# A change to a kernel

A Trainium2 kernel in Tile for eight cores. Each change is traced through the code before it is run; then its result is given, and at the end why.

## The inputs

From the reference program:

~~~python
kernel_name = 'mk_xattn_ffn_d1_seqx_r4_b8bc81'
~~~

The reference program's inputs, by name, type and shape, before any split over the cores:

~~~text
x: bfloat16 [8, 112, 1024]
ctx_4096: bfloat16 [8, 375, 1024]
L0_xattn_Wq: bfloat16 [1024, 4096]
L0_xattn_Wk: bfloat16 [1024, 512]
L0_xattn_Wv: bfloat16 [1024, 512]
L0_xattn_Wo: bfloat16 [4096, 1024]
L0_ffn_gate_w: bfloat16 [1024, 8]
L0_ffn_up_w: bfloat16 [1024, 2048]
L0_ffn_down_w: bfloat16 [2048, 1024]
L0_ffn_fc1_w: bfloat16 [1024, 512]
L0_ffn_fc2_w: bfloat16 [512, 1024]
L0_ffn_expert_w: bfloat16 [512, 512]
L0_ffn_ln_gamma: bfloat16 [1024]
L0_ffn_ln_beta: bfloat16 [1024]
~~~

## The kernel

This version passes the check below.

~~~python
import contextlib
import ml_dtypes
import numpy as np
import concourse.bass as bass
import concourse.tile as tile
from concourse import mybir
from concourse.libnrt import (
    PhysicalAddress,
    TRN2_NUM_CORES_PER_NODE,
    get_dma_mask_from_physical,
    logical_to_physical_core_id,
)
from concourse.kernels.custom_comms.operand import DstId, remote_transfer
BF = mybir.dt.bfloat16
F32 = mybir.dt.float32
ACTF = mybir.ActivationFunctionType
ALU = mybir.AluOpType
AX = mybir.AxisListType
D = 1024
NT = 112
NC_ = 375
KV = NT + NC_
KVP = 512
H2 = NT // 2
EPS = 1e-5
XPAD = 384
LAP = XPAD - NC_
CN = (128, 128, 128, KV - XPAD)
NDT = 20
def input_shard_spec():
    pair = ("core_a", "core_b")
    return {
        "x": (pair, None, None),
        "ctx_4096": (pair, None, None),
        "L0_xattn_Wq": (None, "hbm"),
        "L0_xattn_Wk": (None, "hbm"),
        "L0_xattn_Wv": (None, "hbm"),
        "L0_xattn_Wo": ("hbm", None),
    }
def _arm_info(arm):
    rank = arm.logical % 8
    first = arm.logical - rank
    phys = [
        logical_to_physical_core_id(
            (first + r) % TRN2_NUM_CORES_PER_NODE, arm.node_id_4, trn_type="TRN2"
        )
        for r in range(8)
    ]
    return rank, phys
def _engines(ps, pd, n=16):
    mask = get_dma_mask_from_physical(ps, pd)
    mine = [e for e in range(16) if mask >> e & 1][:n]
    return sum(1 << e for e in mine), len(mine)
def kernel(tc, ins, outs):
    nc = tc.nc
    x_in, ctx_in = ins["x"], ins["ctx_4096"]
    wq_in, wk_in, wv_in, wo_in = (ins["L0_xattn_" + n] for n in ("Wq", "Wk", "Wv", "Wo"))
    f = {n: ins["L0_ffn_" + n] for n in ("gate_w", "up_w", "down_w", "fc1_w", "fc2_w", "expert_w", "ln_gamma", "ln_beta")}
    out = outs[0]
    ET = mybir.EngineType
    ident_d = nc.inline_tensor(np.eye(128).astype(ml_dtypes.bfloat16), name="ident_table")
    nc.scalar.preload_act_table_set("natural_log_exp_and_others")
    with (
        tc.sbuf_pool(name="w", bufs=1) as wp,
        tc.sbuf_pool(name="work", bufs=2) as sp,
        tc.psum_pool(name="psc", bufs=2) as p_sc,
        tc.psum_pool(name="ppt", bufs=2) as p_pt,
        tc.psum_pool(name="pav", bufs=1) as p_av,
        tc.psum_pool(name="pmm", bufs=3) as p_mm,
        tc.tile_pool(name="dram", bufs=1, space=bass.MemoryType.DRAM) as dp,
    ):
        def pers(name, shape, dt=BF, tag=None):
            return wp.tile(shape, dt, name=name, tag=tag or name)
        ident = pers("ident", [128, 128])
        ones = pers("ones", [128, 128])
        onesm = pers("onesm", [128, 128])
        xin = pers("xin", [NT, 2, D])
        wkv = pers("wkv", [128, 2, 8, 256], tag="WKV")
        wk, wv = wkv[:, 0], wkv[:, 1]
        wq = [pers("wq0", [128, 8, 1024], tag="W1"), pers("wq1", [128, 8, 1024], tag="W2")]
        wo = [pers("wo0", [128, 16, 512]), pers("wo1", [128, 16, 512])]
        up = [pers("up0", [128, 8, 1024]), pers("up1", [128, 8, 1024])]
        hTb = [pers("hT0", [128, 8, XPAD], tag="HT0"), pers("hT1", [128, 8, XPAD + 16])]
        ctxs = [[(0, 128), (128, 128), (256, NC_ - 256)],
                [(0, 128 - LAP), (128 - LAP, 128), (256 - LAP, 128)]]
        hT = [[h[:, :, o + a:o + a + n] for a, n in cx] for h, o, cx in zip(hTb, (0, LAP), ctxs)]
        xT = pers("xT", [128, 8, 2, NT])
        q0 = pers("q0", [128, 2, 8, NT])
        q1 = pers("q1", [128, 2, 2, 8, H2])
        kT = [pers("kT_0", [128, 2, KV]), pers("kT_1", [128, 2, KV])]
        v = [pers("v_0", [128, 4, 256]), pers("v_1", [128, 4, 256])]
        a0 = pers("a0", [128, 16, NT])
        a1 = pers("a1", [128, 2, 2, 8, H2])
        part = [pers(f"part{t}", [128, 8, H2]) for t in range(2)]
        recv = [pers(f"recv{t}", [128, 8, H2]) for t in range(2)]
        own0 = pers("own0", [128, 8, H2], F32)
        probs = [pers(f"probs{i}", [128, KVP]) for i in range(6)]
        gamma = pers("gamma", [H2, D])
        beta = pers("beta", [H2, D])
        epst = pers("epst", [128, 1], F32)
        gate = pers("gate", [128, 8, 8])
        exw = pers("exw", [128, 4, 512])
        HALVES, WHOLE = [slice(0, 512), slice(512, D)], [slice(0, D)]
        groups = [(0, 0, H2, WHOLE), (1, 0, H2, HALVES)]
        gath = [[dp.tile([8, g[2], p.stop - p.start], BF, name=f"gath{i}{j}") for j, p in enumerate(g[3])]
                for i, g in enumerate(groups)]
        dma = nc.sync.dma_start
        wkr = wk_in.rearrange("(k p) n -> p k n", p=128)
        adma = nc.scalar.dma_start
        rows = ctx_in.rearrange("b s d -> (b s) d")
        def ctx_load(b, c):
            r0 = c * 128 + b * (2 * NC_ - XPAD)
            nc.sync.dma_start_transpose(out=hTb[b][:, :, c * 128:(c + 1) * 128], in_=rows[r0:r0 + 128, :])
        ctx_load(0, 0)
        adma(out=wk, in_=wkr)
        pid = nc.sync.partition_id()
        own = (pid & 1) * H2
        oth = H2 - own
        dma(out=xin[0:H2], in_=x_in[:, bass.ds(oth, H2), :].rearrange("b s d -> s b d"))
        dma(out=xin[H2:NT], in_=x_in[:, bass.ds(own, H2), :].rearrange("b s d -> s b d"))
        ctx_load(0, 1)
        ctx_load(0, 2)
        ctx_load(1, 0)
        dma(out=ident[:], in_=ident_d[:])
        dma(out=wv, in_=wv_in.rearrange("(k p) n -> p k n", p=128))
        ctx_load(1, 1)
        ctx_load(1, 2)
        pid_a = nc.scalar.partition_id()
        wqv = wq_in.rearrange("(k p) n -> p k n", p=128)
        for i in range(4):
            dma(out=wq[0][:, :, i * 256:(i + 1) * 256], in_=wqv[:, :, i * 256:(i + 1) * 256])
        nc.vector.memset(probs[0][:], 0.0)
        nc.gpsimd.memset(epst[:], EPS)
        nc.gpsimd.memset(ones[:], 1.0)
        nc.gpsimd.memset(onesm[:], 1.0 / D)
        for t in probs[1:]:
            nc.gpsimd.memset(t[:, KV:KVP], 0.0)
        mm = nc.tensor.matmul
        def rstd_of(mv, n):
            rstd = sp.tile([n, 1], F32, name="rstd", tag="rstd")
            nc.scalar.activation(rstd[:], mv[:, 1:2], ACTF.Ln, bias=epst[0:n], scale=1.0)
            nc.scalar.activation(rstd[:], rstd[:], ACTF.Exp, scale=-0.5)
            return rstd
        def aggr(st, n):
            mv = sp.tile([n, 2], F32, name="mv", tag="mv")
            nc.vector.bn_aggr(mv[:], st[:].rearrange("p a b -> p (a b)"))
            return mv
        xn, ln1 = [], {}
        def ln1_stats(b):
            st = sp.tile([NT, 2, 6], F32, name="st", tag="bnst")
            for i in range(2):
                nc.vector.bn_stats(st[:, i, :], xin[:, b, i * 512:(i + 1) * 512])
            ln1[b] = aggr(st, NT)
        def ln1_stats_act(b):
            junk = sp.tile([NT, D], BF, name="junk", tag="xn", bufs=3)
            sums = sp.tile([NT, 2], F32, name="sums", tag="sums")
            nc.scalar.activation(junk[:], xin[:, b, :], ACTF.Copy, accum_out=sums[:, 0:1])
            nc.scalar.activation(junk[:], xin[:, b, :], ACTF.Square, accum_out=sums[:, 1:2])
            mv = sp.tile([NT, 2], F32, name="mv", tag="mv")
            sq = sp.tile([NT, 1], F32, name="msq", tag="msq")
            nc.vector.tensor_scalar(mv[:], sums[:], 1.0 / D, None, op0=ALU.mult)
            nc.vector.tensor_tensor(sq[:], mv[:, 0:1], mv[:, 0:1], op=ALU.mult)
            nc.vector.tensor_tensor(mv[:, 1:2], mv[:, 1:2], sq[:], op=ALU.subtract)
            nc.vector.tensor_scalar(mv[:, 1:2], mv[:, 1:2], 0.0, None, op0=ALU.max)
            ln1[b] = mv
        def ln1_norm(b):
            mv = ln1[b]
            rstd = rstd_of(mv, NT)
            t = sp.tile([NT, D], BF, name=f"xn{b}", tag="xn", bufs=3)
            nc.vector.tensor_scalar(t[:], xin[:, b, :], mv[:, 0:1], rstd[:], op0=ALU.subtract, op1=ALU.mult)
            xn.append(t)
        evac_turn = [0]
        early = [True]
        def evac(dst, src):
            evac_turn[0] ^= 1
            if evac_turn[0] or early[0]:
                nc.scalar.copy(dst, src)
            else:
                nc.vector.tensor_copy(dst, src)
        def x_transpose(b):
            def go():
                ps = p_mm.tile([128, 8, 128], BF, name="tps", tag="mm")
                for k in range(8):
                    nc.tensor.transpose(ps[:, k, 0:NT], xn[b][:, k * 128:(k + 1) * 128], ident[0:NT, 0:NT])
                if b == 0:
                    nc.vector.tensor_copy(xT[:, :, b, :], ps[:, :, 0:NT])
                    nc.vector.tensor_copy(hTb[0][:, :, NC_:XPAD], ps[:, :, 0:LAP])
                else:
                    nc.scalar.copy(xT[:, :, b, :], ps[:, :, 0:NT])
                    nc.scalar.copy(hTb[1][:, :, XPAD:XPAD + LAP], ps[:, :, 0:LAP])
            return go
        def k_ctx(b, c):
            def go():
                ps = p_mm.tile([128, 2, 128], F32, name="kps", tag="mm")
                a, n = ctxs[b][c]
                for h in range(2):
                    for k in range(8):
                        mm(ps[:, h, 0:n], wk[:, k, h * 128:(h + 1) * 128], hT[b][c][:, k, :], start=(k == 0), stop=(k == 7))
                evac(kT[b][:, :, a:a + n], ps[:, :, 0:n])
            return go
        def k_x(h):
            def go():
                ps = p_mm.tile([128, 2, NT], F32, name="kxps", tag="mm")
                for k in range(8):
                    mm(ps[:].rearrange("p b n -> p (b n)"), wk[:, k, h * 128:(h + 1) * 128],
                       xT[:, k].rearrange("p b n -> p (b n)"), start=(k == 0), stop=(k == 7))
                nc.vector.tensor_copy(kT[0][:, h, NC_:KV], ps[:, 0, :])
                nc.scalar.copy(kT[1][:, h, NC_:KV], ps[:, 1, :])
            return go
        def v_proj(b, c):
            def go():
                ps = p_mm.tile([128, 512], F32, name="vps", tag="mm")
                n = CN[c]
                for k in range(8):
                    if c == 3:
                        lhs = xT[:, k, b, NT - n:NT]
                    else:
                        lhs = hTb[b][:, k, b * LAP + c * 128:b * LAP + (c + 1) * 128]
                    mm(ps[0:n, 0:256], lhs, wv[:, k, :], start=(k == 0), stop=(k == 7))
                evac(v[b][0:n, c, :], ps[0:n, 0:256])
            return go
        SC = float(1.0 / np.sqrt(128.0))
        def q_proj(kv, g):
            def go():
                ps = p_mm.tile([128, 2, 2, NT], F32, name="qps", tag="mm")
                for i in range(2):
                    for k in range(8):
                        mm(ps[:, i].rearrange("p b n -> p (b n)"), wq[kv][:, k, (g + i) * 128:(g + i + 1) * 128],
                           xT[:, k].rearrange("p b n -> p (b n)"), start=(k == 0), stop=(k == 7))
                nc.vector.tensor_scalar(q0[:, kv, g:g + 2, :], ps[:, :, 0, :], SC, None, op0=ALU.mult)
                nc.scalar.mul(
                    q1[:, kv, :, g:g + 2, :].rearrange("p t g n -> p g t n"),
                    ps[:, :, 1, :].rearrange("p g (t n) -> p g t n", t=2), SC)
            return go
        def q_early(g):
            def go():
                ps = p_mm.tile([128, 2, 168], F32, name="qps", tag="mm")
                for i in range(2):
                    for k in range(8):
                        mm(ps[:, i], wq[1][:, k, (g + i) * 128:(g + i + 1) * 128],
                           xT[:, k].rearrange("p b n -> p (b n)")[:, 0:168], start=(k == 0), stop=(k == 7))
                nc.vector.tensor_scalar(q0[:, 1, g:g + 2, :], ps[:, :, 0:NT], SC, None, op0=ALU.mult)
                nc.scalar.mul(q1[:, 1, 0, g:g + 2, :], ps[:, :, NT:168], SC)
            return go
        def q_late(g):
            def go():
                ps = p_mm.tile([128, 4, H2], F32, name="qps", tag="mm")
                for i in range(4):
                    for k in range(8):
                        mm(ps[:, i], wq[1][:, k, (g + i) * 128:(g + i + 1) * 128], xT[:, k, 1, H2:NT],
                           start=(k == 0), stop=(k == 7))
                nc.scalar.mul(q1[:, 1, 1, g:g + 4, :], ps[:], SC)
            return go
        chunks = []
        for kv in range(2):
            qf = q0[:, kv].rearrange("p g n -> p (g n)")
            af = a0[:, kv * 8:(kv + 1) * 8, :].rearrange("p g n -> p (g n)")
            for j in range(7):
                chunks.append((0, kv, 128, qf[:, j * 128:(j + 1) * 128], af[:, j * 128:(j + 1) * 128]))
        for js in (range(4), range(4, 7)):
            for kv in range(2):
                qf = q1[:, kv].rearrange("p t g n -> p (t g n)")
                af = a1[:, kv].rearrange("p t g n -> p (t g n)")
                for j in js:
                    chunks.append((1, kv, 128, qf[:, j * 128:(j + 1) * 128], af[:, j * 128:(j + 1) * 128]))
        NCH = len(chunks)
        state, sums_of = {}, {}
        ris = pers("ris", [128, NCH], F32)
        def stage_s(i):
            b, kv, m, q, _ = chunks[i]
            ps = p_sc.tile([128, 512], F32, name="sps", tag="sc")
            mm(ps[0:m, 0:KV], q, kT[b][:, kv, :], start=True, stop=True)
            nm = sp.tile([128, 1], F32, name="nm", tag="nm", bufs=4)
            nc.vector.tensor_reduce(nm[0:m], ps[0:m, 0:KV], axis=AX.X, op=ALU.max, negate=True)
            pr = probs[i % 6]
            rs = sp.tile([128, 1], F32, name="rs", tag="rs", bufs=4)
            nc.scalar.activation(pr[0:m, 0:KV], ps[0:m, 0:KV], ACTF.Exp, bias=nm[0:m], scale=1.0, accum_out=rs[0:m])
            ri = ris[:, i:i + 1]
            nc.vector.reciprocal(ri[0:m], rs[0:m])
            sums_of[i] = ri
            if i < NDT:
                nc.vector.tensor_scalar(pr[:, 0:KV], pr[:, 0:KV], ri, None, op0=ALU.mult)
                pt = sp.tile([128, 4, 128], BF, name="ptd", tag="ptd", bufs=5)
                nc.sync.dma_start_transpose(out=pt[:], in_=pr[:])
                state[i] = pt
                return
            dg = sp.tile([128, 128], BF, name="dg", tag="dg", bufs=4)
            nc.vector.tensor_scalar(dg[0:m, 0:m], ident[0:m, 0:m], ri[0:m], None, op0=ALU.mult)
            state[i] = (pr, dg)
        def stage_t(i):
            b, kv, m, _, _ = chunks[i]
            pr, dg = state.pop(i)
            ps = p_pt.tile([128, 4, 128], F32, name="ptps", tag="pt")
            for c in range(4):
                mm(ps[:, c, 0:m], pr[0:m, c * 128:(c + 1) * 128], dg[0:m, 0:m], start=True, stop=True)
            pt = sp.tile([128, 4, 128], BF, name="pt", tag="pt", bufs=3)
            nc.scalar.copy(pt[:, :, 0:m], ps[:, :, 0:m])
            state[i] = pt
        def stage_v(i):
            b, kv, m, _, dst = chunks[i]
            pt = state.pop(i)
            pl, tg = (p_pt, "pt") if i < NDT - 2 and i % 3 else (p_av, "av")
            ps = pl.tile([128, 128], F32, name="avps", tag=tg)
            for c in range(4):
                n = CN[c]
                mm(ps[:, 0:m], v[b][0:n, c, kv * 128:(kv + 1) * 128], pt[0:n, c, 0:m], start=(c == 0), stop=(c == 3))
            if i < NDT:
                nc.scalar.copy(dst, ps[:, 0:m])
            else:
                nc.vector.tensor_copy(dst, ps[:, 0:m])
        wo_t = {}
        def wo_both(c):
            def go():
                if c % 4 == 0:
                    wo_t[0] = p_mm.tile([128, 4, NT], F32, name="wops", tag="mm")
                ps = wo_t[0]
                for h in range(16):
                    mm(ps[:, c % 4, :], wo[c // 4][:, h, (c % 4) * 128:(c % 4 + 1) * 128], a0[:, h, :],
                       start=(h == 0), stop=False, skip_group_check=True)
                mm(ps[:, c % 4, H2:NT], xin[:, 0, c * 128:(c + 1) * 128], ident[0:NT, H2:NT],
                   start=False, stop=True, skip_group_check=True)
                if c % 4 == 3:
                    nc.vector.tensor_copy(part[0][:, c - 3:c + 1, :], ps[:, :, 0:H2])
                    nc.scalar.copy(own0[:, c - 3:c + 1, :], ps[:, :, H2:NT])
            return go
        def wo_peer(c):
            def go():
                if c == 0:
                    wo_t[1] = p_mm.tile([128, 8, H2], F32, name="wop", tag="mm")
                ps = wo_t[1]
                for h in range(16):
                    mm(ps[:, c, :], wo[c // 4][:, h, (c % 4) * 128:(c % 4 + 1) * 128], a1[:, h // 8, 0, h % 8, :],
                       start=(h == 0), stop=(h == 15))
                if c == 7:
                    evac(part[1][:], ps[:])
            return go
        ffn = {0: {}, 1: {}}
        ffw = {}
        def wo_own(cs, hs):
            def go():
                if 2 not in wo_t:
                    wo_t[2] = p_mm.tile([128, 8, H2], F32, name="woo", tag="mm")
                ps = wo_t[2]
                for c in cs:
                    for h in hs:
                        mm(ps[:, c, :], wo[c // 4][:, h, (c % 4) * 128:(c % 4 + 1) * 128], a1[:, h // 8, 1, h % 8, :],
                           start=(h == 0 and c == 0), stop=False, skip_group_check=True)
                    if 15 in hs:
                        mm(ps[:, c, :], xin[:, 1, c * 128:(c + 1) * 128], ident[0:NT, H2:NT],
                           start=False, stop=True, skip_group_check=True)
                if 15 in hs and 7 in cs:
                    S = ffn[1]
                    S["x2"] = sp.tile([128, 8, H2], BF, name="x2", tag="x2")
                    S["sq"] = sp.tile([128, 8, H2], BF, name="sq", tag="sq")
                    nc.vector.tensor_tensor(S["x2"][:], ps[:], recv[1][:], op=ALU.add)
                    nc.vector.tensor_tensor(S["sq"][:], S["x2"][:], S["x2"][:], op=ALU.mult)
            return go
        def x2_first():
            S = ffn[0]
            S["x2"] = sp.tile([128, 8, H2], BF, name="x2", tag="x2")
            S["sq"] = sp.tile([128, 8, H2], BF, name="sq", tag="sq")
            nc.gpsimd.tensor_tensor(S["x2"][:], own0[:], recv[0][:], op=ALU.add)
            nc.vector.tensor_tensor(S["sq"][:], S["x2"][:], S["x2"][:], op=ALU.mult)
        def ln2(t):
            S = ffn[t]
            def go():
                ps = p_mm.tile([128, 2, H2], F32, name="lnps", tag="mm")
                for i, s in enumerate((S["x2"], S["sq"])):
                    for k in range(8):
                        mm(ps[:, i, :], onesm[:], s[:, k, :], start=(k == 0), stop=(k == 7))
                mean = sp.tile([128, H2], F32, name="mean", tag="mean")
                var = sp.tile([128, H2], F32, name="var", tag="var")
                yc = sp.tile([128, 8, H2], F32, name="yc", tag="yc", bufs=1)
                nc.vector.tensor_copy(mean[:], ps[:, 0, :])
                nc.vector.tensor_tensor(var[:], mean[:], mean[:], op=ALU.mult)
                nc.vector.tensor_tensor(var[:], ps[:, 1, :], var[:], op=ALU.subtract)
                nc.vector.tensor_scalar(var[:], var[:], 0.0, None, op0=ALU.max)
                nc.scalar.activation(var[:], var[:], ACTF.Ln, bias=epst[:], scale=1.0)
                nc.scalar.activation(var[:], var[:], ACTF.Exp, scale=-0.5)
                nc.vector.tensor_tensor(yc[:], S["x2"][:], mean[:].unsqueeze(1).to_broadcast([128, 8, H2]), op=ALU.subtract)
                S["yT"] = sp.tile([128, 8, H2], BF, name="yT", tag="yT")
                nc.vector.tensor_tensor(S["yT"][:], yc[:], var[:].unsqueeze(1).to_broadcast([128, 8, H2]), op=ALU.mult)
            return go
        tail = [{} for _ in groups]
        def x2_rows(gi):
            t, lo, n, _ = groups[gi]
            G = tail[gi]
            def unit(i):
                def go():
                    if "xb" not in G:
                        G["xb"] = sp.tile([n, D], BF, name="xb", tag="xn", bufs=3)
                    ps = p_sc.tile([n, 512], F32, name="x2ps", tag="sc")
                    for c in range(4):
                        mm(ps[:, c * 128:(c + 1) * 128], ffn[t]["x2"][:, i * 4 + c, lo:lo + n], ident[:], start=True, stop=True)
                    nc.vector.tensor_tensor(G["xb"][:, HALVES[i]], ps[:], beta[0:n, HALVES[i]], op=ALU.add)
                return go
            return [unit(i) for i in range(2)]
        def ffn_units(t):
            S = ffn[t]
            def gate_u():
                ps = p_mm.tile([H2, 8], F32, name="gps", tag="mm")
                for k in range(8):
                    mm(ps[:], S["yT"][:, k, :], gate[:, k, :], start=(k == 0), stop=(k == 7))
                top = sp.tile([H2, 8], F32, name="top", tag="top")
                nc.vector.max(top[:], ps[:])
                rw = sp.tile([H2, 1], F32, name="rw", tag="rw")
                nc.vector.tensor_tensor(rw[:], top[:, 0:1], top[:, 1:2], op=ALU.add)
                dg = sp.tile([H2, H2], BF, name="rwd", tag="rwd")
                nc.vector.tensor_scalar(dg[:], ident[0:H2, 0:H2], rw[:], None, op0=ALU.mult)
                S["dg"] = dg
            def fc1_u():
                ps = p_mm.tile([128, 4, H2], F32, name="f1ps", tag="mm")
                for m in range(4):
                    for k in range(8):
                        mm(ps[:, m, :], ffw["fc1"][:, k, m * 128:(m + 1) * 128], S["yT"][:, k, :], start=(k == 0), stop=(k == 7))
                z = sp.tile([128, 4, H2], BF, name="z", tag="z")
                nc.scalar.copy(z[:], ps[:])
                S["z"] = z
            hid = S["hid"] = sp.tile([128, 16, H2], BF, name="hid", tag="hid")
            def up_u(j):
                def go():
                    ps = p_mm.tile([128, 4, H2], F32, name="ups", tag="mm")
                    for m in range(4):
                        for k in range(8):
                            lo = (j % 2) * 512 + m * 128
                            mm(ps[:, m, :], up[j // 2][:, k, lo:lo + 128], S["yT"][:, k, :],
                               start=(k == 0), stop=(k == 7))
                    r = sp.tile([128, 4, H2], BF, name="relu", tag="relu")
                    nc.scalar.activation(r[:], ps[:], ACTF.Relu)
                    nc.vector.tensor_tensor(hid[:, j * 4:(j + 1) * 4, :], r[:], r[:], op=ALU.mult)
                return go
            def bc_u():
                ps = p_mm.tile([128, H2], F32, name="bcps", tag="mm")
                mm(ps[:], ones[0:H2, :], S["dg"][:], start=True, stop=True)
                bc = sp.tile([128, H2], F32, name="bc", tag="bc")
                nc.vector.tensor_copy(bc[:], ps[:])
                S["bc"] = bc
            def ex_u():
                ps = p_mm.tile([128, 4, H2], F32, name="exps", tag="mm")
                for m in range(4):
                    for k in range(4):
                        mm(ps[:, m, :], exw[:, k, m * 128:(m + 1) * 128], S["z"][:, k, :], start=(k == 0), stop=(k == 3))
                e = sp.tile([128, 4, H2], BF, name="ex", tag="ex")
                nc.vector.tensor_tensor(e[:], ps[:], S["bc"][:].unsqueeze(1).to_broadcast([128, 4, H2]), op=ALU.mult)
                S["ex"] = e
            return dict(gate=gate_u, fc1=fc1_u, up=[up_u(j) for j in range(4)], bc=bc_u, ex=ex_u)
        def tail_units(gi):
            t, lo, n, _ = groups[gi]
            S, G = ffn[t], tail[gi]
            last = gi == len(groups) - 1
            pool, tag = (p_sc, "sc") if gi == 1 else (p_pt, "pt")
            def down_u(c):
                def go(middle=None):
                    q = c // 2
                    if c % 2 == 0 or last and c == 7:
                        G["dps"] = p_mm.tile([128, 2, n], F32, name="dps", tag="mm")
                    ps = G["dps"]
                    for i in range(16):
                        if i == 8 and middle:
                            middle()
                        mm(ps[:, c % 2, :], ffw[f"down{c // 4}"][:, i, (c % 4) * 128:(c % 4 + 1) * 128], S["hid"][:, i, lo:lo + n],
                           start=(i == 0), stop=False)
                    for i in range(4):
                        mm(ps[:, c % 2, :], ffw["fc2"][:, i, c * 128:(c + 1) * 128], S["ex"][:, i, lo:lo + n], start=False, stop=(i == 3))
                    if last and c >= 6:
                        if c == 6:
                            G["sT", q] = sp.tile([128, 2, n], BF, name="sT", tag="sT", bufs=4)
                            nc.scalar.copy(G["sT", q][:, 0, :], ps[:, 0, :])
                        else:
                            nc.vector.tensor_copy(G["sT", q][:, 1, :], ps[:, 1, :])
                    elif c % 2:
                        sT = sp.tile([128, 2, n], BF, name="sT", tag="sT", bufs=4)
                        nc.scalar.copy(sT[:], ps[:])
                        G["sT", q] = sT
                return go
            if last:
                where = [(0, 512), (512, 384), (896, 128)]
            else:
                where = [(0, 512), (512, 512)]
            def back_u(j):
                c0, w = where[j]
                def go():
                    if j == 0:
                        G["st"] = sp.tile([n, len(where), 6], F32, name="fst", tag=f"fst{gi}")
                    pl, tg = (p_av, "av") if last and j == 2 else (pool, tag)
                    ps = G["fin", j] = pl.tile([n, 512], F32, name="finps", tag=tg)
                    for c in range(c0 // 128, (c0 + w) // 128):
                        mm(ps[:, c * 128 - c0:(c + 1) * 128 - c0], G["sT", c // 2][:, c % 2, :], ident[:], start=True, stop=True)
                    nc.vector.bn_stats(G["st"][:, j, :], ps[:, 0:w])
                return go
            def fin_u():
                mv = aggr(G["st"], n)
                rstd = rstd_of(mv, n)
                nmr = sp.tile([n, 1], F32, name="nmr", tag="nmr")
                u = sp.tile([n, D], BF, name="u", tag="nrm")
                r = G["res"] = sp.tile([n, D], BF, name="res", tag="res")
                if last:
                    lo, hi = HALVES
                    ngm = sp.tile([n, 1], F32, name="ngm", tag="ngm")
                    nc.vector.tensor_scalar(ngm[:], mv[:, 0:1], -1.0, None, op0=ALU.mult)
                    nc.vector.scalar_tensor_tensor(u[:, lo], G["fin", 0][:], mv[:, 0:1], gamma[0:n, lo], op0=ALU.subtract, op1=ALU.mult)
                    nc.scalar.activation(nmr[:], ngm[:], ACTF.Identity, scale=rstd[:])
                    (c1, w1), (c2, w2) = where[1:]
                    nc.scalar.activation(u[:, c1:c1 + w1], G["fin", 1][:, 0:w1], ACTF.Identity, bias=nmr[:], scale=rstd[:])
                    nc.vector.tensor_scalar(u[:, lo], u[:, lo], rstd[:], None, op0=ALU.mult)
                    nc.vector.tensor_tensor(r[:, lo], u[:, lo], G["xb"][:, lo], op=ALU.add)
                    nc.vector.tensor_scalar(u[:, c2:c2 + w2], G["fin", 2][:, 0:w2], mv[:, 0:1], rstd[:], op0=ALU.subtract, op1=ALU.mult)
                    nc.vector.tensor_tensor(u[:, hi], u[:, hi], gamma[0:n, hi], op=ALU.mult)
                    nc.vector.tensor_tensor(r[:, hi], u[:, hi], G["xb"][:, hi], op=ALU.add)
                else:
                    nc.vector.scalar_tensor_tensor(nmr[:], mv[:, 0:1], -1.0, rstd[:], op0=ALU.mult, op1=ALU.mult)
                    for i, h in enumerate(HALVES):
                        nc.scalar.activation(u[:, h], G["fin", i][:], ACTF.Identity, bias=nmr[:], scale=rstd[:])
                    for i, h in enumerate(HALVES):
                        e = nc.vector if i else nc.gpsimd
                        e.tensor_tensor(u[:, h], u[:, h], gamma[0:n, h], op=ALU.mult)
                        e.tensor_tensor(r[:, h], u[:, h], G["xb"][:, h], op=ALU.add)
            return [down_u(c) for c in range(8)], [back_u(j) for j in range(len(where))], fin_u
        GROUPS = [list(range(8))]
        POOL = [mybir.EngineType.Pool]
        NARMS = 4 * TRN2_NUM_CORES_PER_NODE
        coll = contextlib.ExitStack()
        cc = []
        def open_collective():
            cc.append(coll.enter_context(tc.collective(
                replica_groups=GROUPS, shared_outs=[r[:] for r in recv] + [g[:] for gt in gath for g in gt], sems=6)))
        def send_peer(t):
            tcc = cc[0]
            for arm in tc.SwitchCoreId(POOL, n=NARMS):
                rank, phys = _arm_info(arm)
                pd = phys[rank ^ 1]
                mask, n = _engines(phys[rank], pd)
                pa = PhysicalAddress.from_phys(pd)
                tcc.remote_dma_fused([remote_transfer(
                    dst_ids=[DstId(rid=arm.pa.rid, pnc=pa.pnc)], dma_engine_mask=mask,
                    remote_sem=tcc.sems[t].sem, src=part[t][:].rearrange("p a b -> p (a b)"),
                    dst=recv[t][:].rearrange("p a b -> p (a b)"))])
                tcc.wait_inc(tcc.sems[t], n, acquire=[recv[t][:]])
        def send_out(gi):
            tcc = cc[0]
            t, lo, n, pieces = groups[gi]
            res = tail[gi]["res"]
            for arm in tc.SwitchCoreId(POOL, n=NARMS):
                rank, phys = _arm_info(arm)
                for i, p in enumerate(pieces):
                    sem = tcc.sems[2 + gi + i]
                    if rank == 0:
                        total = sum(_engines(phys[r], phys[0])[1] for r in range(1, 8))
                        tcc.wait_inc(sem, total, acquire=[gath[gi][i][:]])
                    else:
                        mask, ne = _engines(phys[rank], phys[0])
                        pa = PhysicalAddress.from_phys(phys[0])
                        tcc.remote_dma_fused([remote_transfer(
                            dst_ids=[DstId(rid=arm.pa.rid, pnc=pa.pnc)], dma_engine_mask=mask,
                            remote_sem=sem.sem, src=res[:, p], dst=gath[gi][i][rank, :, :])])
            nc.sync.dma_start(out=out[t, lo:lo + n, :], in_=res[:])
            ov = out[:].rearrange("(k b) s d -> b k s d", b=2)
            for i, p in enumerate(pieces):
                gv = gath[gi][i][:].rearrange("(k h) s d -> h k s d", h=2)
                nc.sync.dma_start(out=ov[t, :, H2 + lo:H2 + lo + n, p], in_=gv[1], cond=(pid == 0))
                if gi == 0:
                    nc.sync.dma_start(out=ov[t, 1:4, lo:lo + n, p], in_=gv[0, 1:4], cond=(pid == 0))
                else:
                    nc.scalar.dma_start(out=ov[t, 1:4, lo:lo + n, p], in_=gv[0, 1:4], cond=(pid_a == 0))
        with tc.manual_schedule(engines={ET.PE, ET.Activation, ET.DVE, ET.SP}):
            wps = p_mm.tile([128, 512], F32, name="wps", tag="mm")
            def warm(n):
                for _ in range(n):
                    mm(wps[:], probs[0][:, 0:128], probs[0][:], start=True, stop=True)
            warm(10)
            ln1_stats(0)
            k_ctx(0, 0)()
            ln1_stats_act(1)
            ln1_norm(0)
            ln1_norm(1)
            warm(3)
            k_ctx(0, 1)()
            k_ctx(0, 2)()
            k_ctx(1, 0)()
            x_transpose(0)()
            x_transpose(1)()
            v_proj(0, 0)()
            v_proj(0, 1)()
            pieces = []
            def later(tile_, rows_, cols, src):
                def go(after=None, pool=False):
                    t, view = tile_(), src()
                    dst = t[:, rows_, cols]
                    if after is not None:
                        (nc.gpsimd if pool else nc.vector).tensor_copy(dst[0:1, 0, 0:1], after)
                    (nc.gpsimd.dma_start if pool else dma)(out=dst, in_=view)
                pieces.append(go)
            def made(name, shape, tag):
                if name not in ffw:
                    ffw[name] = pers(name, shape, tag=tag)
                return ffw[name]
            def weight(tile_, src, nk, step, col0, ncol):
                for k in range(0, nk, step):
                    later(tile_, slice(k, k + step), slice(0, ncol),
                          lambda k=k: src.rearrange("(k p) n -> p k n", p=128)[:, k:k + step, col0:col0 + ncol])
            for i in range(4):
                later(lambda: wq[1], slice(0, 8), slice(i * 256, (i + 1) * 256),
                      lambda i=i: wqv[:, :, 1024 + i * 256:1024 + (i + 1) * 256])
            for i in range(2):
                weight(lambda i=i: wo[i], wo_in, 16, 2, i * 512, 512)
            weight(lambda: made("fc1", [128, 8, 512], "HT0"), f["fc1_w"], 8, 2, 0, 512)
            weight(lambda: gate, f["gate_w"], 8, 8, 0, 8)
            for i in range(2):
                weight(lambda i=i: up[i], f["up_w"], 8, 1, i * 1024, 1024)
            weight(lambda: exw, f["expert_w"], 4, 2, 0, 512)
            weight(lambda: made("down0", [128, 16, 512], "W1"), f["down_w"], 16, 2, 0, 512)
            weight(lambda: made("fc2", [128, 4, 1024], "WKV"), f["fc2_w"], 4, 1, 0, 1024)
            for i in range(2):
                for k in (0, 8):
                    later(lambda: made("down1", [128, 16, 512], "W2"), slice(k, k + 8), slice(i * 256, (i + 1) * 256),
                          lambda i=i, k=k: f["down_w"].rearrange("(k p) n -> p k n", p=128)[:, k:k + 8, 512 + i * 256:768 + i * 256])
            for p in pieces[:4]:
                p()
            del pieces[:4]
            early[0] = False
            for h in range(2):
                k_x(h)()
            v_proj(0, 2)()
            v_proj(0, 3)()
            for g in range(0, 4, 2):
                q_proj(0, g)()
        with tc.manual_schedule(engines={ET.PE, ET.SP, ET.Pool}):
            B0 = 14
            fills = {i: [] for i in range(NCH + 3)}
            def spread(units, lo, hi):
                n = hi - lo
                for j, u in enumerate(units):
                    fills[lo + j * n // len(units)].append(u)
            f0 = ffn_units(0)
            f1 = ffn_units(1)
            spread([q_proj(0, 4), q_proj(0, 6), q_early(0), q_early(2), k_ctx(1, 1), q_early(4), k_ctx(1, 2),
                    q_early(6)] + [v_proj(1, c) for c in range(4)], 0, 18)
            fills[18] += [q_late(0)]
            spread([wo_both(c) for c in range(8)] + [q_late(4)], 19, 25)
            spread([wo_peer(c) for c in range(8)], 25, 30)
            fills[29] += [ln2(0)]
            fills[30] += [wo_own(range(4), range(13))]
            for s in range(NCH + 3):
                if s < NCH:
                    stage_s(s)
                fl = fills[s]
                for u in fl[:len(fl) // 2]:
                    u()
                if NDT <= s - 2 < NCH:
                    stage_t(s - 2)
                for u in fl[len(fl) // 2:]:
                    u()
                if 0 <= s - 5 < NDT:
                    stage_v(s - 5)
                if NDT <= s - 3 < NCH:
                    stage_v(s - 3)
                for _ in range(1 if s < NDT and s % 2 == 0 or NDT <= s < NDT + 5 else 2):
                    if s < NDT:
                        pieces.pop(0)(sums_of[s][0:1], pool=True)
                    elif s < NCH:
                        pieces.pop(0)(sums_of[s][0:1])
                    else:
                        pieces.pop(0)(chunks[s - 3][4][0:1, 0:1])
                if s == 24:
                    dma(out=gamma[:], in_=f["ln_gamma"][:].unsqueeze(0).to_broadcast([H2, D]))
                    dma(out=beta[:], in_=f["ln_beta"][:].unsqueeze(0).to_broadcast([H2, D]))
                if s == NDT + 2:
                    settled = sp.tile([128, 1], BF, name="settled", tag="settled", bufs=1)
                    nc.gpsimd.tensor_copy(settled[:], chunks[NDT - 3][4][:, 127:128])
                    open_collective()
                if s == NDT + 4:
                    send_peer(0)
                    x2_first()
                if s == 30:
                    send_peer(1)
        with tc.manual_schedule(engines={ET.PE}):
            wo_own(range(4, 8), range(13))()
            wo_own(range(8), range(13, 16))()
            f0["fc1"]()
            f0["gate"]()
            for p in pieces:
                p(ffn[1]["x2"][0:1, 0, 0:1])
            f0["up"][0]()
            f0["up"][1]()
            ln2(1)()
            for u in (f0["up"][2], f0["up"][3], f0["bc"], f0["ex"]):
                u()
            dn, bk, fin = tail_units(0)
            dn[0]()
            dn[1]()
            f1["gate"]()
            f1["fc1"]()
            f1["up"][0]()
            dn[2]()
            dn[3]()
            f1["bc"]()
            dn[4]()
            bk[0]()
            for c in range(5, 8):
                dn[c]()
            for u in x2_rows(0):
                u()
            f1["up"][1]()
            bk[1]()
            f1["up"][2]()
            f1["up"][3]()
            f1["ex"]()
            for u in x2_rows(1):
                u()
            dn, bk, fin1 = tail_units(1)
            dn[0]()
            fin()
            send_out(0)
            for c in range(1, 5):
                dn[c]()
            bk[0]()
            dn[5]()
            dn[6]()
            dn[7](middle=bk[1])
            bk[2]()
        with tc.manual_schedule(engines={ET.PE, ET.Activation, ET.DVE}):
            fin1()
        with tc.manual_schedule(engines={ET.PE}):
            send_out(1)
            coll.close()
~~~

## The check

Each version is built for the chip and then run in the instruction-level simulator with its race detector on. The run must end, and the outputs must be finite and agree with the reference within bounds. A version can fail by a data race, a semaphore race, a deadlock, NaN or inf, wrong values, a read of memory that it has not written, or a refusal by the build. The simulator fills memory that was never written with NaN and refuses most reads of bytes that still belong to an earlier tile. Tile gives a tile its slot at its first write; tiles of one tag take their slots in the order in which the code first writes them, while other ready work may be reordered; a deadlock over slots is found when the kernel is built. The race detector takes semaphore waits and drains, with what follows from them, as order. Queue order serves between TensorE's matmuls and transposes, except in the row-tile case below; on another engine it does not order a compute instruction's write after an earlier compute instruction's read, whatever the distance. It also counts as data races, when nothing orders them, two engines on one PSUM bank and 32-partition quadrant, reads included; two matmuls from different row tiles of one tiling mode into one bank and quadrant; and two Pool instructions in which different Q7 cores both read or both write the same 16 partitions, the cores being counted from each operand's start partition. A wait on an engine's compute instruction covers its earlier compute instructions. Most reads of SBUF or PSUM bytes last written under another tensor's name are refused, padding included.

## Change 1, to the kernel above

~~~diff
--- before.py
+++ after.py
@@ -26,7 +26,7 @@
 XPAD = 384
 LAP = XPAD - NC_
 CN = (128, 128, 128, KV - XPAD)
-NDT = 20
+NDT = 22
 def input_shard_spec():
     pair = ("core_a", "core_b")
     return {
@@ -304,7 +304,7 @@
             for c in range(4):
                 n = CN[c]
                 mm(ps[:, 0:m], v[b][0:n, c, kv * 128:(kv + 1) * 128], pt[0:n, c, 0:m], start=(c == 0), stop=(c == 3))
-            if i < NDT:
+            if i < NDT - 4:
                 nc.scalar.copy(dst, ps[:, 0:m])
             else:
                 nc.vector.tensor_copy(dst, ps[:, 0:m])
@@ -636,9 +636,8 @@
             spread([q_proj(0, 4), q_proj(0, 6), q_early(0), q_early(2), k_ctx(1, 1), q_early(4), k_ctx(1, 2),
                     q_early(6)] + [v_proj(1, c) for c in range(4)], 0, 18)
             fills[18] += [q_late(0)]
-            spread([wo_both(c) for c in range(8)] + [q_late(4)], 19, 25)
-            spread([wo_peer(c) for c in range(8)], 25, 30)
-            fills[29] += [ln2(0)]
+            spread([wo_both(c) for c in range(8)] + [q_late(4)], 19, 27)
+            spread([wo_peer(c) for c in range(8)], 27, 31)
             fills[30] += [wo_own(range(4), range(13))]
             for s in range(NCH + 3):
                 if s < NCH:
@@ -675,6 +674,7 @@
                     send_peer(1)
         with tc.manual_schedule(engines={ET.PE}):
             wo_own(range(4, 8), range(13))()
+            ln2(0)()
             wo_own(range(8), range(13, 16))()
             f0["fc1"]()
             f0["gate"]()
~~~

### Trace

1. The diff, hunk by hunk.
- `NDT = 22`: chunks 20 and 21 move to the DMA transpose path (tag "ptd"). It also shifts the `stage_t`/`stage_v` ranges, the choice of av/pt pool, the `settled` chunk, and the steps of `open_collective`, `send_peer(0)` and `x2_first`.
- `if i < NDT - 4`: the `stage_v` evacuation goes to ScalarE for i < 18 and to VectorE above.
- The spreads: `wo_both` plus `q_late(4)` over 19..27, `wo_peer` over 27..31; `ln2(0)` leaves fills[29].
- `ln2(0)()` comes after the second `wo_own` call, with tag "mm" and tiles mean, var, yc, yT.

2. Chunk numbering. Batch 0 gives 14 chunks, 0..13. Then `js=range(4)` gives kv0 14..17 and kv1 18..21, and `range(4,7)` gives kv0 22, 23, 24 and kv1 25, 26, 27. NCH = 28, and the loop runs s = 0..30.

3. NDT = 22 in the loop. `stage_v(s - 5)` handles 0..21 at s = 5..26. `stage_t(s - 2)` handles 22..27 at s = 24..29, and `stage_v(s - 3)` handles them at s = 25..30. At s = 25 chunks 20 and 22 are both consumed; at s = 26, 21 and 23. Each state entry exists by then: 22 is transposed at 24 and used at 25. "ptd" has 5 slots, and tile 21 needs the slot freed by `stage_v(16)` at s = 21. That matmul sits on PE and does not depend on transpose 21, so there is no cycle.

4. Is probs complete for 22..27 on the PE path? `stage_t` reads columns up to 512; columns 487..511 were zeroed by memset and `activation` writes only 0:KV. Closed by `nc.gpsimd.memset(t[:, KV:KVP], 0.0)`, and by the full memset of probs[0].

5. Evacuation hunk. VectorE reads PSUM fp32 and writes bf16 a1 in SBUF, a legal form. `settled` reads chunk 19's output at s = 24; `stage_v(19)` runs at s = 24 before that line. It closes.

6. First spread, by hand: 9 units, n = 8, position 19 + j*8//9. j = 0,1 → 19; 2 → 20; 3 → 21; 4 → 22; 5 → 23; 6 → 24; 7 → 25; 8 → 26. The last `wo_both` is at 25, so part[0] is complete before `send_peer(0)` at s = 26. `q_late(4)` lands at 26; with the old bounds it was 19 + 8*6//9 = 24.

7. Question: who reads what `q_late(4)` writes? It writes `q1[:, 1, 1, g:g + 4, :]`, that is kv 1, t 1, heads 4..7. In the flat `(t g n)` view, t = 1 starts at column 8*56 = 448, so heads 4..7 are columns 672..895. Chunk 25 (j = 4) reads 512..639: heads 1..3, written by `q_late(0)` at fills[18]. Chunk 26 (j = 5) reads 640..767, of which 672..767 are heads 4 and 5.

8. At s = 26 the loop body begins `if s < NCH: stage_s(s)`, and only afterwards `for u in fl[:len(fl) // 2]` and the second half run. fills[26] holds one unit, so `q_late(4)` runs in the second half. Thus `mm(ps[0:m, 0:KV], q, kT[b][:, kv, :], ...)` for chunk 26 precedes the only writer of those columns.
Other writers of q1: `q_proj(0, g)` writes kv 0 and `q_early` writes `q1[:, 1, 0, ...]`, t = 0. Neither covers t = 1 of kv 1. Dependencies follow code order, so the late write becomes a write after the read and cannot rescue it. PE order is manual too.

9. Could the bytes hold something usable? q1 is a "w" tile with its own tag and one buffer, so those columns have never been written in this kernel. The simulator holds NaN there. A NaN stationary operand makes NaN rows of scores in chunk 26. Chunk 27 (columns 768..895) is read at s = 27, after `q_late(4)`, and is sound.

10. Remaining places. `wo_peer`: 8 units, n = 4, two each at 27..30. It reads t = 0 columns up to 447, finished by `stage_v(21)` at s = 26. `wo_peer(7)` is the second unit of fills[30] and precedes `send_peer(1)`. `wo_own(range(4), range(13))` needs kv 1's columns up to 727, covered by chunk 26's `stage_v` at s = 29, and kv 0's up to 895, covered by chunk 24's at s = 27. It closes.

11. Moved `ln2(0)`: x2 and sq are written by `x2_first` at s = 26, and yT is made before `f0["fc1"]()`. Its "mm" tile is one of three beside the open `wo_t[2]`. Pieces: 33 + 5 + 8 = 46 popped of 55, and the other nine go in the tail loop. wq1's slot goes to down1 only there, after `q_late(4)`. These close.

12. Weighing: one fault, certain on every schedule: chunk 26's score matmul reads 96 columns of q1 that only `q_late(4)`, later in the same step, writes. The read itself is met first; NaN in the scores and outputs is its consequence, so E is the neighbouring label. The forecast is a failure by a read of memory never written.

Verdict before the run: it reads memory that it has not written, or goes out of bounds (chance of passing: 3 in 100).

### Result

The version read memory that it had not written, or went out of bounds.

~~~text
concourse.bass_interp.WorkerFailure: Worker process crashed during simulation: 1 (exit code 1), 2 (exit code 1), 3 (exit code 1), 4 (exit code 1), 5 (exit code 1), 6 (exit code 1), 7 (exit code 1), 8 (exit code 1)
Worker 1 raised RuntimeError: Attempt to read data for sbuf tensor q1_130 (id: 21) accessed memory that's partially uninitialized
(The other workers' errors are in this exception's `raised`, and on stderr.)
~~~

## Trying a fix

Step 8 found it: worker 1's `q1_130` is the tile `q1`, and "partially uninitialized" fits chunk 26, whose 128 columns are 640..767, with only 672..767 unwritten. The bound 27 puts `q_late(4)` at s = 26, after that read.

~~~diff
--- before.py
+++ after.py
@@ -637,5 +637,5 @@
                     q_early(6)] + [v_proj(1, c) for c in range(4)], 0, 18)
             fills[18] += [q_late(0)]
-            spread([wo_both(c) for c in range(8)] + [q_late(4)], 19, 27)
+            spread([wo_both(c) for c in range(8)] + [q_late(4)], 19, 26)
             spread([wo_peer(c) for c in range(8)], 27, 31)
             fills[30] += [wo_own(range(4), range(13))]
~~~

With n = 7 the ninth unit lands at 19 + 56//9 = 25, so `q_late(4)` precedes `stage_s(26)` and `stage_s(27)`. The last `wo_both` lands at 24, after its inputs and before `send_peer(0)`; its "mm" tile is evacuated before `q_late(4)` takes one. No tile is added. The remaining risk is a fault in the later sends or the moved `ln2(0)` that the crash hid; slots and orders recounted there hold. Chance of passing: 91 in 100.

The patched version passed the check.

The pass confirms that `q_late(4)` at s = 25 is early enough in the simulator; the patched version was not run on a chip. The patch cures the fault. It gives up one step of the widened spread: the last three `wo_both` units also run a step earlier than in the failing version. Adding `q_late(4)` to `fills[25]` separately would be another place to mend. The moved `ln2(0)` and the evacuation hunk were not tested alone.

## Why change 1 failed

The rule comes from code and message: for most reads, a tile's bytes need a writer earlier in the code than their reader. Tile takes dependencies from that order, so it cannot move a later write ahead of the read. In the original kernel the bounds 19, 25 protected the read by placing the writer at step 24. A chip would be harmed (not run): the scores would use whatever SBUF held there.

The trace in hindsight. The forecast was right. Steps 6 to 8 decided it, and they hold. The result settles the read of unwritten q1 bytes. The pass of the patched version, with only the upper bound of that spread altered, reports nothing against the transposed chunks 20 and 21, the moved `ln2(0)` or the shifted evacuation in the simulator.

To carry over. When the bounds or the list of a spread schedule change, recompute the step of every unit in it, the appended last one above all, and compare it with the step of the first reader of the columns it writes, counting what runs earlier within the same step.
